# A change to a kernel

A Trainium2 kernel in raw Bass. Each change is traced through the code before it is run; then its result is given, and at the end why.

## The inputs

The reference program's inputs, by name, type and shape:

~~~text
x: float32 [8, 512, 256]
itok_B_0_7: int32 [8]
condB_tauraws: float32 [8]
cond_256: float32 [8, 64]
condB_bn2: float32 [8]
cond_1024: float32 [8, 256]
L0_cond_weight: float32 [8, 256, 256]
L0_cond_bias: float32 [8, 256]
L0_attn_Wq: float32 [256, 256]
L0_attn_Wk: float32 [256, 256]
L0_attn_Wv: float32 [256, 256]
L0_attn_Wo: float32 [256, 256]
L0_attn_G1: float32 [256, 16]
L0_attn_G2: float32 [16, 256]
L0_attn_gamma: float32 [256]
L0_attn_beta: float32 [256]
L0_attn_theta: float32 [16, 1, 16]
L0_cond2_tau_ctx: float32 []
L0_cond2_Wg: float32 [256, 512]
L0_cond2_bg: float32 [256]
L0_cond2_Wn1: float32 [64, 256]
L0_cond2_bn1: float32 [64]
L0_cond2_Wsoma: float32 [256, 256]
L0_cond2_bsoma: float32 [256]
L0_cond2_Wtemp: float32 [256, 256]
L0_cond2_btemp: float32 [256]
L0_cond2_Wout: float32 [256, 256]
L0_cond2_gamma: float32 [256]
L0_cond2_beta: float32 [256]
L0_ffn_w_gate: float32 [1024, 256]
L0_ffn_w_up: float32 [1024, 256]
L0_ffn_w_down: float32 [256, 1024]
~~~

## The kernel

This version passes the check below.

~~~python
import concourse.bass as bass
from concourse import mybir
from contextlib import ExitStack
import numpy as np
NB, NT, CH = 8, 512, 256
NJ = 4
P = 128
MAGIC = 12582912.0
WP = {}
_off = 0
for _n, _w in (("g1", 256), ("g2", 256), ("wo", 512), ("wg", 1024), ("wn1", 256), ("wsoma", 512), ("wtemp", 512),
               ("wout", 512), ("wn2", 8), ("bg", 2), ("bsoma", 2), ("btemp", 2), ("bn1", 1), ("taurow", 1)):
    WP[_n] = (_off, _off + _w)
    _off += _w
WPN = _off
BP = {}
_off = 0
for _n, _w in (("theta", 256), ("tau", 9), ("ga", 256), ("ba", 256), ("gc", 256), ("bc", 256), ("blend", 2048)):
    BP[_n] = (_off, _off + _w)
    _off += _w
BPN = _off
CP = {}
_off = 0
for _n, _w in (("ident", 128), ("mask", 128), ("diff", 128), ("smask", 256), ("ncol", 4), ("tail", 1), ("pexp", 512)):
    CP[_n] = (_off, _off + _w)
    _off += _w
CPN = _off
class Tok:
    def __init__(self, sem, value, at=0.0):
        self.sem, self.value, self.at = sem, value, at
class Queue:
    def __init__(self, sem, strict, lag):
        self.sem, self.strict, self.lag = sem, strict, lag
        self.rate = 2.1 if lag == 0.2 else 1.0
        self.count, self.items, self.seen, self.clock = 0, [], {}, 0.0
    def wait(self, *toks):
        for t in toks:
            if t is None:
                continue
            self.clock = max(self.clock, t.at)
            if self.seen.get(t.sem, 0) < t.value:
                self.seen[t.sem] = t.value
                self.items.append(lambda e, t=t: e.wait_ge(t.sem, t.value))
    def op(self, waits, *fns):
        if self.strict and self.count:
            self.wait(Tok(self.sem, self.count))
        self.wait(*waits)
        for f, cost in fns:
            self.clock += cost * self.rate
        for f, cost in fns[:-1]:
            self.items.append(f)
        self.count += 1
        last = fns[-1][0]
        self.items.append(lambda e: last(e).then_inc(self.sem, 1))
        return Tok(self.sem, self.count, self.clock + self.lag)
    def dma(self, waits, sem, value, fn):
        self.wait(*waits)
        self.items.append(lambda e: fn(e).then_inc(sem, 16))
        return Tok(sem, value, self.clock + 3.0)
class Bank:
    def __init__(self, ap):
        self.ap, self.free = ap, []
class Ring:
    def __init__(self, banks):
        self.banks = banks
    def take(self):
        b = min((b for b in self.banks if b.free is not None), key=lambda b: max([t.at for t in b.free], default=0.0))
        w, b.free = b.free, None
        return b, w
def build(nc, x, xT, condW, ids, wpack, wqkv, bpack, cpack, ffnw, out):
    f32, bf16, i32 = mybir.dt.float32, mybir.dt.bfloat16, mybir.dt.int32
    ALU = mybir.AluOpType
    ACT = mybir.ActivationFunctionType
    AX = mybir.AxisListType.X
    ctx = ExitStack()
    with ctx:
        def sb(name, shape, dt=f32):
            return ctx.enter_context(nc.sbuf_tensor(name, shape, dt))
        def sem(name):
            return ctx.enter_context(nc.semaphore(name))
        W = sb("W", [P, WPN])
        B = sb("B", [P, BPN])
        C = sb("C", [P, CPN])
        PX = C[0:32, CP["pexp"][0]:CP["pexp"][1]].rearrange("p (j t) -> p j t", j=4)
        IDS = sb("IDS", [1, NB], i32)
        WQ = sb("WQ", [P, 2, 1024])
        CS = sb("CS", [P, NJ, 512])
        L = sb("L", [P, 8, P])
        UBL = sb("UBL", [32, CH])
        END = sb("END", [P, 8])
        LA = sb("LA", [P, 16])
        ALC = sb("ALC", [P, 1])
        ONES = sb("ONES", [P, P])
        EPS = sb("EPS", [P, 2])
        HB = sb("HB", [P, 6])
        FW = sb("FW", [P, 3, 2048], bf16)
        WS = sb("WS", [P, 8])
        X = sb("X", [P, NJ, CH])
        XT = sb("XT", [P, 2, NT])
        CW = sb("CW", [P, 514])
        YT = sb("YT", [P, 2, NT])
        TH = sb("TH", [P, 2, 512])
        TG = sb("TG", [P, 3, CH])
        V = sb("V", [P, 2, 512])
        SQK = TH
        QP = sb("QP", [P, 2, 512])
        KP = sb("KP", [P, 2, 512])
        QT = sb("QT", [P, 2, 512])
        KT = sb("KT", [P, 2, 512])
        EB = sb("EB", [P, 4, 4, P])
        SS = sb("SS", [P, 2, CH])
        OT = sb("OT", [P, 2, 2, P])
        OG = sb("OG", [P, 2, CH])
        ON = OG
        BN = sb("BN", [P, 2, 6])
        MV = sb("MV", [P, 2, 2])
        RS = sb("RS", [P, 2, 2])
        X1 = sb("X1", [P, 3, NJ, CH])
        X1T = sb("X1T", [P, 2, 2, NT])
        CT = sb("CT", [P, 2, NT])
        WGT = sb("WGT", [P, 2, NT])
        GT = WGT
        H1 = sb("H1", [65, NT])
        MT = sb("MT", [P, 32])
        MOD = sb("MOD", [P, 2, NJ, 8])
        AP_ = sb("AP_", [P, NJ, 32])
        G = sb("G", [P, 2, NJ, CH])
        UB = sb("UB", [32, 2, CH])
        GD = sb("GD", [P, 2, 4, CH])
        SC1 = GD[:, 0, :, :].rearrange("p a b -> p (a b)")
        TT = sb("TT", [P, 2, NT])
        SM = sb("SM", [P, 2, NT])
        TP = sb("TP", [P, 2, NT])
        SG = TP
        BN2 = sb("BN2", [P, 4, 6])
        MV2 = sb("MV2", [P, 4, 2])
        RS2 = sb("RS2", [P, 4, 2])
        ZN = sb("ZN", [P, 4, CH])
        ZG = ZN
        ZM = ZN
        AM = sb("AM", [P, 8, 4])
        ZQ = sb("ZQ", [P, 4, CH], bf16)
        FT = sb("FT", [P, 2, 4])
        FH = sb("FH", [P, 1024])
        FS = FH
        HP = sb("HP", [P, 2, 1024])
        STG = HP[:, :, :].rearrange("p a b -> p (a b)")
        HM = sb("HM", [P, 1024], bf16)
        IDB = sb("IDB", [P, P], bf16)
        HQ = sb("HQ", [P, 2, 1024], bf16)
        banks = [ctx.enter_context(nc.psum_tensor(f"ps{i}", [P, 512], f32)) for i in range(8)]
        ring = Ring([Bank(b) for b in banks[:6]])
        TB = Bank(banks[6])
        SB = Bank(banks[7])
        pe, act, dve, pool, sp = (Queue(sem("s_" + n), n in ("act", "dve", "pool"), lag) for n, lag in (("pe", 0.25), ("act", 0.25), ("dve", 0.15), ("pool", 0.2), ("sp", 0)))
        s_w, s_b, s_c, s_i, s_f, s_u, s_q, s_b2, s_g = (sem("d" + n) for n in "wbcifuqBg")
        s_x = [sem(f"dx{i}") for i in range(NJ)]
        s_xt, s_cw = sem("dxt"), sem("dcw")
        s_o = [sem(f"do{i}") for i in range(12)]
        T = {}
        def got(*k):
            return T.get(k)
        def w_(n):
            return W[:, WP[n][0]:WP[n][1]]
        def b_(n):
            return B[:, BP[n][0]:BP[n][1]]
        def c_(n):
            return C[:, CP[n][0]:CP[n][1]]
        def size(a):
            n = 1
            for v in a.shape[1:]:
                n *= v
            return n
        def mm(o, l, r, start=True, stop=True):
            return (lambda e: e.matmul(o, l, r, start=start, stop=stop, skip_group_check=True),
                    size(r) * 0.42e-3 if r.dtype == bf16 else max(size(r) * 0.84e-3, size(l) * 1.1e-3))
        def tr(o, i):
            return lambda e: e.transpose(o, i, c_("ident")), 0.11
        def trb(o, i):
            return lambda e: e.transpose(o, i, IDB[:, :]), 0.06
        def half(bk):
            return bk.ap[:, :].bitcast(bf16)
        def af(o, i, f, bias=0.0, scale=1.0):
            return lambda e: e.activation(o, i, f, bias=bias, scale=scale), 0.1 + size(o) * 0.84e-3
        def el(o, fn):
            return fn, 0.08 + size(o) * 1.05e-3
        def tt(o, a, b, op):
            return el(o, lambda e: e.tensor_tensor(o, a, b, op))
        def ts(o, a, s1, op0, s2=None, op1=None):
            if op1 is None:
                return el(o, lambda e: e.tensor_scalar(o, a, s1, None, op0))
            return el(o, lambda e: e.tensor_scalar(o, a, s1, s2, op0, op1))
        def stt(o, a, s, b, op0, op1):
            return el(o, lambda e: e.scalar_tensor_tensor(o, a, s, b, op0, op1))
        def cp(o, a):
            return el(o, lambda e: e.tensor_copy(o, a))
        def rec(o, a):
            return el(o, lambda e: e.reciprocal(o, a))
        def red_(o, a, op, absolute=False):
            return el(a, lambda e: e.tensor_reduce(o, a, AX, op, apply_absolute_value=absolute))
        def ms(o, v):
            return el(o, lambda e: e.memset(o, v))
        def bst(o, a):
            return el(a, lambda e: e.bn_stats(o, a))
        def bag(o, a):
            return el(o, lambda e: e.bn_aggr(o, a))
        ident, mask = c_("ident"), c_("mask")
        t_i = sp.dma([], s_i, 16, lambda e: e.dma_start(IDS[:, :], ids))
        t_c = act.dma([], s_c, 16, lambda e: e.dma_start(C[:, :], cpack))
        t_b = act.dma([], s_b, 16, lambda e: e.dma_start(B[:, 0:BP["blend"][0]], bpack[0:BP["blend"][0]].partition_broadcast(P)))
        def load(b):
            v = 16 * (b + 1)
            def cw(e):
                r = e.value_load(IDS[0:1, b:b + 1], min_val=0, max_val=NB - 1)
                return e.dma_start(CW[:, :], condW[bass.ds(r, 1), :, :].rearrange("a p n -> (a p) n"))
            T["cw", b] = sp.dma([t_i, got("y", b - 1)], s_cw, v, cw)
            T["xt", b] = sp.dma([got("y", b - 1)], s_xt, v, lambda e: e.dma_start(XT[:, :, :], xT[b]))
        def load_x(b, j):
            T["x", b, j] = sp.dma([got("x1", 4 * (b - 1) + j)], s_x[j], 16 * (b + 1),
                                  lambda e: e.dma_start(X[:, j, :], x[b, :, j, :]))
        load(0)
        t_g = sp.dma([], s_g, 16, lambda e: e.dma_start(W[:, 0:512], wpack[:, 0:512]))
        t_wq = sp.dma([], s_q, 16, lambda e: e.dma_start(WQ[:, :, 0:768], wqkv))
        t_w = sp.dma([], s_w, 16, lambda e: e.dma_start(W[:, 512:], wpack[:, 512:]))
        for j in range(NJ):
            load_x(0, j)
        t_b2 = sp.dma([], s_b2, 16, lambda e: e.dma_start(B[:, BP["blend"][0]:], bpack[BP["blend"][0]:].partition_broadcast(P)))
        t_idb = dve.op([t_c], cp(IDB[:, :], c_("ident")))
        t_one = dve.op([], ms(ONES[:, :], 1.0))
        t_ap0 = dve.op([], ms(AP_[:, :, :], 0.0))
        t_v0 = dve.op([], ms(V[:, :, :], 0.0))
        t_h1 = dve.op([], ms(H1[64:65, :], 1.0))
        dve.op([], ms(EPS[:, 0:1], 4e-5))
        t_eps = dve.op([], ms(EPS[:, 1:2], -0.5))
        bk, fr = ring.take()
        g1, g2 = w_("g1")[0:16, :], w_("g2")[0:16, :]
        t1 = pe.op([t_g] + fr, *[mm(bk.ap[:, k * 256:(k + 1) * 256], g1[:, k * P:(k + 1) * P], g2) for k in range(2)])
        t_wg = act.op([t1], af(WQ[:, :, 768:1024], bk.ap[:, :].rearrange("p (k n) -> p k n", k=2), ACT.Copy))
        bk.free = [t_wg]
        TWO_PI = 6.283185307179586
        c1, c2 = 6.28125, 0.0019350051879882812
        c3 = TWO_PI - c1 - c2
        def rotation(j0, j1):
            n = (j1 - j0) * 256
            ang, red, rnd = STG[:, 0:n], STG[:, 1024:1024 + n], SC1[:, 0:n]
            t = None
            for j in range(j0, j1):
                t = dve.op([t_b, t_c, T.get(("cs", 0))], ts(ang[:, (j - j0) * 256:(j - j0 + 1) * 256], b_("theta"), c_("ncol")[:, j:j + 1], ALU.mult))
            t_s = T.get(("cs", 0))
            for cs, off in ((0, 0.25), (1, 0.0)):
                t = dve.op([t, t_s], ts(rnd, ang, 1.0 / TWO_PI, ALU.mult, off, ALU.add))
                t = dve.op([t], ts(rnd, rnd, MAGIC, ALU.add, MAGIC, ALU.subtract))
                t = dve.op([t], stt(red, rnd, -c1, ang, ALU.mult, ALU.add))
                t = dve.op([t], stt(red, rnd, -c2, red, ALU.mult, ALU.add))
                t = dve.op([t], stt(red, rnd, -c3, red, ALU.mult, ALU.add))
                t = dve.op([t], ts(red, red, off * TWO_PI, ALU.add, 3.1415925, ALU.min))
                t = dve.op([t], ts(red, red, -3.1415925, ALU.max))
                dst = CS[:, j0:j1, :].rearrange("p j (h c d) -> p j h c d", h=16, c=2)[:, :, :, cs, :]
                t_s = act.op([t], af(dst, red.rearrange("p (j h d) -> p j h d", j=j1 - j0, h=16), ACT.Sin))
            t = dve.op([t_s], ts(CS[:, j0:j1, :], CS[:, j0:j1, :], 0.5, ALU.mult))
            for j in range(j0, j1):
                T["cs", j] = t
        rotation(0, 1)
        t_half = dve.op([t_w], ts(HB[:, :], W[:, WP["bg"][0]:WP["bg"][0] + 6], 0.5, ALU.mult))
        bl = b_("blend").rearrange("p (d c) -> p d c", d=8)
        blc = b_("blend").rearrange("p (d c) -> p c d", d=8)
        def stream_tables():
            yield [("sqk", 0)]
            rotation(1, 4)
            yield [("rq", 0)]
            t0 = dve.op([], ms(LA[:, :], 0.0))
            t0 = dve.op([t_b], cp(LA[:, 0:9], b_("tau")))
            t0 = dve.op([t_w, t0], cp(LA[:, 9:10], w_("taurow")))
            p1, p2 = SC1[:, 0:16], SC1[:, 16:32]
            t1 = dve.op([t0, T["cs", 3]], stt(p1, LA[:, :], -1.0, LA[:, :], ALU.mult, ALU.max))
            t1 = act.op([t1], af(p2, p1, ACT.Exp, scale=-1.0))
            t1 = act.op([t1], af(p1, p2, ACT.Ln, bias=1.0))
            t1 = dve.op([t1], stt(LA[:, :], LA[:, :], 0.0, p1, ALU.max, ALU.add))
            t_la = dve.op([t1], ts(LA[:, :], LA[:, :], -1.0, ALU.mult))
            mx = STG[:, 0:256]
            t2 = dve.op([t_b2, T["cs", 3]], red_(mx, blc, ALU.max))
            t2 = dve.op([t2], tt(bl, bl, mx.unsqueeze(1).to_broadcast([P, 8, CH]), ALU.subtract))
            T["alc"] = act.op([t_la], af(ALC[:, :], LA[:, 8:9], ACT.Exp))
            for d in range(8):
                t1 = act.op([t_la, t_c], af(L[:, d, :], c_("diff"), ACT.Exp, scale=LA[:, d:d + 1]))
            T["end"] = act.op([t_la], af(END[:, :], LA[:, 0:8], ACT.Exp, scale=c_("tail")))
            T["px"] = act.op([t_la], af(PX[:, :, :], c_("pexp")[0:32, :].rearrange("p (j t) -> p j t", j=4), ACT.Exp,
                                        scale=LA[0:32, 9:10]))
            t2 = act.op([t2], af(bl, bl, ACT.Exp))
            T["L"] = dve.op([t1], tt(L[:, :, :], L[:, :, :], mask.unsqueeze(1).to_broadcast([P, 8, P]), ALU.mult))
            yield [("em", 1)]
            t2 = dve.op([t2], red_(mx, blc, ALU.add))
            t2 = dve.op([t2], rec(mx, mx))
            yield [("em", 2)]
            T["bl"] = dve.op([t2], tt(bl, bl, mx.unsqueeze(1).to_broadcast([P, 8, CH]), ALU.mult))
            T["ubl"] = None
            for j in range(NJ):
                T["ubl"] = act.dma([T["bl"]], s_u, 64,
                                   lambda e, j=j: e.dma_start(UBL[8 * j:8 * j + 8, :], B[0:1, BP["blend"][0]:BP["blend"][1]]
                                                              .rearrange("p (d c) -> p d c", d=8)))
        def ffn_weights():
            s = STG
            for n in range(3):
                yield ["bl"] if n == 0 else [("fw", n - 1)]
                td = sp.dma([T["bl"] if n == 0 else T["fw", n - 1]], s_f, 16 * (n + 1), lambda e, n=n: e.dma_start(s[:, :], ffnw[n]))
                T["wld", n] = td
                yield [("wld", n)]
                T["wsum", n] = dve.op([td], red_(WS[:, n:n + 1], s[:, :], ALU.add, True))
                yield [("wsum", n)]
                bk, fr = ring.take()
                t = pe.op([T["wsum", n], t_one] + fr, mm(bk.ap[:, 0:1], ONES[:, :], WS[:, n:n + 1]))
                T["ws", n] = t = dve.op([t], ts(WS[:, n:n + 1], bk.ap[:, 0:1], 1.0 / 262144, ALU.mult, 1e-5, ALU.max))
                bk.free = [t]
                t = dve.op([t], rec(WS[:, 3 + n:4 + n], WS[:, n:n + 1]))
                T["wq1", n] = t = dve.op([t], ts(s[:, :], s[:, :], WS[:, 3 + n:4 + n], ALU.mult, MAGIC, ALU.add))
                yield [("wq1", n)]
                T["wq2", n] = t = dve.op([t], ts(s[:, :], s[:, :], MAGIC + 1, ALU.min, MAGIC - 1, ALU.max))
                yield [("wq2", n)]
                T["fw", n] = dve.op([t], ts(FW[:, n, :], s[:, :], MAGIC, ALU.subtract))
            yield [("fw", 2)]
            t = dve.op([T["ws", 0], T["ws", 1]], stt(WS[:, 6:7], WS[:, 0:1], 0.5, WS[:, 1:2], ALU.mult, ALU.mult))
            T["ws", 3] = dve.op([T["ws", 0]], ts(WS[:, 7:8], WS[:, 0:1], 0.5, ALU.mult))
            T["ws", 4] = t
        NC = NB * NJ
        def N(*keys):
            return [k for k in keys if all(not isinstance(v, int) or v >= 0 for v in k[1:2])]
        def G_(*keys):
            return [T[k] for k in N(*keys)]
        def vheads(s):
            v = V[:, s, :]
            return bass.AP(v.tensor, v.offset, [list(v.ap[0]), [64, 8], [48, 2], [1, 16]])
        def vgroup(s, g):
            v = V[:, s, 128 * g:128 * g + 1]
            return bass.AP(v.tensor, v.offset, [list(v.ap[0]), [64, 2], [48, 2], [1, 16]])
        def stream_a():
            for b in range(NB):
                for o in range(2):
                    yield [("cw", b), ("xt", b)] + N(("proj", 4 * b - 1))
                    bk, fr = ring.take()
                    t = pe.op([T["cw", b], T["xt", b]] + fr,
                              *[mm(bk.ap[:, :], CW[:, h * 256 + o * P:h * 256 + (o + 1) * P], XT[:, h, :], h == 0, h == 1)
                                for h in range(2)])
                    ty = act.op([t] + G_(("proj", 4 * b - 1)), af(YT[:, o, :], bk.ap[:, :], ACT.Identity, bias=CW[:, 512 + o:513 + o]))
                    bk.free = [ty]
                T["y", b] = ty
                if b + 1 < NB:
                    load(b + 1)
                for j in range(NJ):
                    c = 4 * b + j
                    s, s3 = c % 2, c % 3
                    cols = slice(j * P, (j + 1) * P)
                    yield [("y", b)] + N(("rk", c - 2), ("rq", c - 2), ("og", c - 3), ("o", c - 2))
                    b1, f1 = ring.take()
                    b2, f2 = ring.take()
                    tp = pe.op([ty, t_wq, t_wg] + f1 + f2,
                               *[mm(bk.ap[:, :], YT[:, h, cols], WQ[:, h, n * 512:(n + 1) * 512], h == 0, h == 1)
                                 for n, bk in ((0, b1), (1, b2)) for h in range(2)])
                    T["proj", c] = tp
                    t1 = act.op([tp] + G_(("rk", c - 2), ("rq", c - 2)), af(TH[:, s, :], b1.ap[:, :], ACT.Tanh, scale=0.5))
                    T["tg", c] = act.op(G_(("og", c - 3)), af(TG[:, s3, :], b2.ap[:, 256:512], ACT.Tanh, scale=0.5))
                    T["v", c] = act.op([t_v0] + G_(("o", c - 2)), af(vheads(s), b2.ap[:, 0:256].rearrange("p (a w e) -> p a w e", a=8, w=2), ACT.Copy))
                    b2.free = [T["v", c]]
                    T["sqk", c] = tq = dve.op([t1], stt(SQK[:, s, :], TH[:, s, :], 1.0, b1.ap[:, :], ALU.add, ALU.mult))
                    b1.free = [tq]
                    yield [("sqk", c), ("cs", j)] + N(("qT", c - 2), ("smm", c - 2), ("kT", c - 2))
                    def rope(eng, dst, col, waits):
                        v = SQK[:, s, col:col + 256].rearrange("p (h d) -> p h d", h=16)
                        return eng.op(waits, tt(dst[:, s, :].rearrange("p (h c d) -> p h c d", h=16, c=2),
                                                v.unsqueeze(2).to_broadcast([P, 16, 2, 16]),
                                                CS[:, j, :].rearrange("p (h c d) -> p h c d", h=16, c=2), ALU.mult))
                    T["rk", c] = rope(pool, KP, 256, [tq, T["cs", j]] + G_(("kT", c - 2), ("smm", c - 2)))
                    T["rq", c] = rope(dve, QP, 0, [tq, T["cs", j]] + G_(("qT", c - 2)))
                    for nm, src, dst, rr in (("q", QP, QT, "rq"), ("k", KP, KT, "rk")):
                        yield [(rr, c)] + N(("e", c - 2), ("o", c - 2))
                        bk, fr = ring.take()
                        t = pe.op([T[rr, c], t_c] + fr, *[tr(bk.ap[:, g * P:(g + 1) * P], src[:, s, g * P:(g + 1) * P]) for g in range(4)])
                        T[nm + "T", c] = act.op([t] + G_(("e", c - 2), ("o", c - 2)), af(dst[:, s, :], bk.ap[:, :], ACT.Copy))
                        bk.free = [T[nm + "T", c]]
        def stream_b():
            for c in range(NC):
                j, s, s3 = c % 4, c % 2, c % 3
                yield [("qT", c), ("kT", c), ("v", c)] + N(("o", c - 1))
                eb = [ring.take() for _ in range(4)]
                te = pe.op([T["qT", c], T["kT", c]] + [w for _, fr in eb for w in fr],
                           *[mm(eb[i][0].ap[:, g * P:(g + 1) * P], KT[32 * i:32 * i + 32, s, g * P:(g + 1) * P],
                                QT[32 * i:32 * i + 32, s, g * P:(g + 1) * P]) for g in range(4) for i in range(4)])
                T["e", c] = te
                if j < NJ - 1:
                    t = pe.op([T["rk", c], T["v", c]] + G_(("ss", c - 1)),
                              *[mm(SB.ap[:, g * 64:(g + 1) * 64], KP[:, s, g * P:(g + 1) * P], vgroup(s, g),
                                   j == 0 and g == 0, g == 3) for g in range(4)])
                    T["smm", c] = t
                for i in range(4):
                    tm = dve.op([te] + G_(("o", c - 1)),
                                tt(EB[:, i, :, :], eb[i][0].ap[:, :].rearrange("p (g n) -> p g n", g=4),
                                   mask.unsqueeze(1).to_broadcast([P, 4, P]), ALU.mult))
                    eb[i][0].free = [tm]
                if j < NJ - 1:
                    T["ss", c] = dve.op([t] + G_(("o", c - 1)), tt(SS[:, s, :], SB.ap[:, 0:256], c_("smask"), ALU.mult))
                else:
                    T["ss", c] = T["ss", c - 1]
                T["em", c] = tm
                yield [("em", c)] + N(("wo", c - 2))
                bk, fr = ring.take()
                fns = []
                if j > 0:
                    fns += [mm(bk.ap[64 * (g % 2):64 * (g % 2) + 64, (g // 2) * P:(g // 2 + 1) * P],
                               SS[:, 1 - s, g * 64:(g + 1) * 64], QT[:, s, g * P:(g + 1) * P], g < 2, False) for g in range(4)]
                for w in range(2):
                    for p in range(8):
                        h = 2 * p + w
                        fns.append(mm(bk.ap[32 * (p % 4):32 * (p % 4) + 32, (p // 4) * P:(p // 4 + 1) * P],
                                      V[:, s, 64 * p + 32 * w:64 * p + 32 * w + 32], EB[:, h % 4, h // 4, :],
                                      j == 0 and w == 0 and p < 4, w == 1))
                to = pe.op([tm, T["v", c], T["qT", c]] + (G_(("ss", c - 1)) if j else []) + fr, *fns)
                T["o", c] = to
                if j == NJ - 1:
                    T["smm", c] = to
                T["ot", c] = act.op([to] + G_(("wo", c - 2)), af(OT[:, s, :, :], bk.ap[:, 0:256].rearrange("p (k n) -> p k n", k=2), ACT.Copy))
                bk.free = [T["ot", c]]
        def stream_c():
            wo = w_("wo").rearrange("p (k n) -> p k n", k=2)
            for c in range(NC):
                b, j, s = c // 4, c % 4, c % 2
                cols = slice(j * P, (j + 1) * P)
                yield [("o", c), ("x", b, j)]
                T["xb", c] = pool.op([T["x", b, j], t_b], tt(X[:, j, :], X[:, j, :], b_("ba"), ALU.add))
                yield [("ot", c), ("tg", c)] + N(("x1", c - 2))
                bk, fr = ring.take()
                T["wo", c] = t = pe.op([T["ot", c], t_w] + fr, *[mm(bk.ap[:, 0:256], OT[:, s, h, :], wo[:, h, :], h == 0, h == 1) for h in range(2)])
                T["og", c] = t = dve.op([t, T["tg", c]] + G_(("x1", c - 2)), stt(OG[:, s, :], TG[:, c % 3, :], 1.0, bk.ap[:, 0:256], ALU.add, ALU.mult))
                bk.free = [t]
                t = dve.op([t], bst(BN[:, s, :], OG[:, s, :]))
                t = dve.op([t] + G_(("on", c - 2)), bag(MV[:, s, :], BN[:, s, :]))
                t = pool.op([t, t_eps] + G_(("on", c - 2)), ts(RS[:, s, 0:1], MV[:, s, 1:2], EPS[:, 0:1], ALU.add))
                T["rs", c] = pool.op([t], tt(RS[:, s, 1:2], RS[:, s, 0:1], EPS[:, 1:2], ALU.pow))
                yield [("rs", c)] + N(("st", c - 12))
                T["on", c] = t = dve.op([T["rs", c]], ts(ON[:, s, :], OG[:, s, :], MV[:, s, 0:1], ALU.subtract, RS[:, s, 1:2], ALU.mult))
                t = pool.op([t, t_b], tt(ON[:, s, :], ON[:, s, :], b_("ga"), ALU.mult))
                T["x1", c] = t = pool.op([t, T["xb", c]] + G_(("st", c - 12)), tt(X1[:, b % 3, j, :], ON[:, s, :], X[:, j, :], ALU.add))
                if b + 1 < NB:
                    load_x(b + 1, j)
                yield [("x1", c)] + N(("gt", b - 2, 1), ("soma", b - 2, 1))
                bk, fr = ring.take()
                t = pe.op([t] + fr, *[tr(bk.ap[:, g * P:(g + 1) * P], X1[:, b % 3, j, g * P:(g + 1) * P]) for g in range(2)])
                T["x1t", c] = act.op([t] + G_(("gt", b - 2, 1), ("soma", b - 2, 1)),
                                     af(X1T[:, b % 2, :, cols], bk.ap[:, 0:256].rearrange("p (k n) -> p k n", k=2), ACT.Copy))
                bk.free = [T["x1t", c]]
        def stream_d():
            wn1 = w_("wn1").rearrange("p (k n) -> p k n", k=2)
            wg = w_("wg").rearrange("p (k n) -> p k n", k=4)
            wsoma = w_("wsoma").rearrange("p (k n) -> p k n", k=2)
            for b in range(NB):
                k = b % 2
                yield [("x1t", 4 * b + 3), "alc", "end"] + N(("wg", b - 1, 1), ("mod", b - 1))
                tx = T["x1t", 4 * b + 3]
                bk, fr = ring.take()
                t = pe.op([tx, t_w] + fr, *[mm(bk.ap[:, :], wn1[:, h, :], X1T[:, k, h, :], h == 0, h == 1) for h in range(2)])
                T["h1", b] = act.op([t, t_h1] + G_(("mod", b - 1)), af(H1[0:64, :], bk.ap[0:64, :], ACT.Gelu, bias=w_("bn1")[0:64, :]))
                bk.free = [T["h1", b]]
                for h in range(2):
                    T["ctx", b] = dve.op([tx, T["alc"]] + G_(("wg", b - 1, 1)), el(CT[:, h, :], lambda e, h=h, k=k: e.tensor_tensor_scan(
                        CT[:, h, :], ALC[:, 0:1].to_broadcast([P, NT]), X1T[:, k, h, :], 0.0, ALU.mult, ALU.add)))
                yield [("h1", b)] + N(("modv", b - 1), ("gd", 4 * (b - 2) + 3), ("u", b - 1))
                bk, fr = ring.take()
                T["mod", b] = t = pe.op([T["h1", b]] + fr, *[mm(bk.ap[:, j * 8:(j + 1) * 8], H1[0:65, j * P:(j + 1) * P], w_("wn2")[0:65, :]) for j in range(4)])
                t = act.op([t] + G_(("modv", b - 1)), af(MT[:, :], bk.ap[:, 0:32], ACT.Tanh, scale=0.5))
                bk.free = [t]
                T["modv", b] = tmod = dve.op([t] + G_(("gd", 4 * (b - 2) + 3), ("apd", b - 1)),
                                             ts(MOD[:, k, :, :], MT[:, :].rearrange("p (j d) -> p j d", j=4), 0.25, ALU.mult, 0.5, ALU.add))
                for j in range(NJ):
                    T["apd", b] = dve.op([tmod, T["end"], t_ap0] + G_(("u", b - 1)), tt(AP_[:, j, 8 * j:8 * j + 8], MOD[:, k, j, :], END[:, :], ALU.mult))
                for o in range(2):
                    yield [("ctx", b)] + N(("gtr", 4 * (b - 1) + 3))
                    bk, fr = ring.take()
                    T["wg", b, o] = t = pe.op([tx, T["ctx", b]] + fr,
                                              *[mm(bk.ap[:, :], wg[:, h, o * P:(o + 1) * P],
                                                   X1T[:, k, h, :] if h < 2 else CT[:, h - 2, :], h == 0, h == 3) for h in range(4)])
                    t = act.op([t, t_half] + G_(("gtr", 4 * (b - 1) + 3)), af(WGT[:, o, :], bk.ap[:, :], ACT.Tanh, bias=HB[:, o:o + 1], scale=0.5))
                    bk.free = [t]
                    T["gt", b, o] = dve.op([t], stt(GT[:, o, :], WGT[:, o, :], 1.0, X1T[:, k, o, :], ALU.add, ALU.mult))
                for o in range(2):
                    yield N(("sg", b - 1, 1))
                    bk, fr = ring.take()
                    T["soma", b, o] = t = pe.op([tx] + fr, *[mm(bk.ap[:, :], wsoma[:, h, o * P:(o + 1) * P], X1T[:, k, h, :], h == 0, h == 1) for h in range(2)])
                    T["sm", b, o] = act.op([t] + G_(("sg", b - 1, 1)), af(SM[:, o, :], bk.ap[:, :], ACT.Gelu, bias=w_("bsoma")[:, o:o + 1]))
                    bk.free = [T["sm", b, o]]
                for j in range(NJ):
                    yield [("gt", b, 1)] + N(("gd", 4 * (b - 2) + j), ("u", b - 2))
                    bk, fr = ring.take()
                    T["gtr", 4 * b + j] = t = pe.op([T["gt", b, 1]] + fr, *[tr(bk.ap[:, o * P:(o + 1) * P], GT[:, o, j * P:(j + 1) * P]) for o in range(2)])
                    T["g", 4 * b + j] = act.op([t] + G_(("gd", 4 * (b - 2) + j), ("u", b - 2)), af(G[:, k, j, :], bk.ap[:, 0:256], ACT.Copy))
                    bk.free = [T["g", 4 * b + j]]
                yield [("g", 4 * b + 3), ("apd", b), "ubl"] + N(("tmp", 4 * (b - 2) + 3))
                bk, fr = ring.take()
                T["u", b] = t = pe.op([T["apd", b]] + [T["g", 4 * b + j] for j in range(4)] + fr,
                                      *[mm(bk.ap[0:32, 0:256], AP_[:, j, :], G[:, k, j, :], j == 0, j == 3) for j in range(4)])
                T["ub", b] = dve.op([t, T["ubl"]] + G_(("tmp", 4 * (b - 2) + 3)), tt(UB[:, k, :], bk.ap[0:32, 0:256], UBL[:, :], ALU.mult))
                bk.free = [T["ub", b]]
        def stream_e():
            for c in range(NC):
                b, j = c // 4, c % 4
                k = b % 2
                bk = TB
                for q in range(2):
                    if q == 0:
                        yield [("g", c), ("modv", b), "bl"] + N(("tmpq", c - 1, q))
                    else:
                        yield N(("tmpq", c - 1, q), ("temp", b - 1, 1))
                    for d in range(4):
                        t = dve.op([T["g", c], T["modv", b], T["bl"]] + G_(("tmpq", c - 1, q)),
                                   stt(GD[:, q, d, :], bl[:, 4 * q + d, :], MOD[:, k, j, 4 * q + d:4 * q + d + 1], G[:, k, j, :], ALU.mult, ALU.mult))
                    T["gd", c] = T["gdq", c, q] = t
                    yield [("gdq", c, q)] + ([("ub", b)] if q else [])
                    fns = []
                    for o in range(2):
                        oc = slice(o * P, (o + 1) * P)
                        for d in range(4):
                            fns.append(mm(bk.ap[:, oc], GD[:, q, d, oc], L[:, 4 * q + d, :], q == 0 and o == 0 and d == 0, False))
                        if j and q:
                            fns.append(mm(bk.ap[:, oc], UB[0:8 * j, k, oc], PX[0:8 * j, j, :], False, False))
                    T["tmpq", c, q] = pe.op([T["gd", c], T["L"], T["px"]] + ([T["ub", b]] if q else bk.free), *fns)
                T["tmp", c] = T["tmpq", c, 1]
                T["tt", c] = act.op([T["tmp", c]] + G_(("temp", b - 1, 1)),
                                    af(TT[:, :, j * P:(j + 1) * P], bk.ap[:, 0:256].rearrange("p (k n) -> p k n", k=2), ACT.Copy))
                bk.free = [T["tt", c]]
        def stream_f():
            wtemp = w_("wtemp").rearrange("p (k n) -> p k n", k=2)
            wout = w_("wout").rearrange("p (k n) -> p k n", k=2)
            for b in range(NB):
                for o in range(2):
                    yield [("tt", 4 * b + 3), ("sm", b, o)] + N(("wout", 4 * (b - 1) + 3))
                    bk, fr = ring.take()
                    T["temp", b, o] = t = pe.op([T["tt", 4 * b + 3]] + fr, *[mm(bk.ap[:, :], wtemp[:, h, o * P:(o + 1) * P], TT[:, h, :], h == 0, h == 1) for h in range(2)])
                    t = act.op([t, t_half] + G_(("wout", 4 * (b - 1) + 3)), af(TP[:, o, :], bk.ap[:, :], ACT.Tanh, bias=HB[:, 4 + o:5 + o], scale=0.5))
                    bk.free = [t]
                    T["sg", b, o] = dve.op([t, T["sm", b, o]], stt(SG[:, o, :], TP[:, o, :], 1.0, SM[:, o, :], ALU.add, ALU.mult))
                for j in range(NJ):
                    c = 4 * b + j
                    s = c % 4
                    yield [("sg", b, 1)] + N(("ztr", c - 4))
                    bk, fr = ring.take()
                    T["wout", c] = t = pe.op([T["sg", b, 1]] + fr, *[mm(bk.ap[:, 0:256], SG[:, h, j * P:(j + 1) * P], wout[:, h, :], h == 0, h == 1) for h in range(2)])
                    T["zc", c] = act.op([t] + G_(("ztr", c - 4)), af(ZN[:, s, :], bk.ap[:, 0:256], ACT.Copy))
                    bk.free = [T["zc", c]]
                    t = dve.op([T["zc", c]], bst(BN2[:, s, :], ZN[:, s, :]))
                    t = dve.op([t] + G_(("zn", c - 4)), bag(MV2[:, s, :], BN2[:, s, :]))
                    t = pool.op([t, t_eps] + G_(("zn", c - 4)), ts(RS2[:, s, 0:1], MV2[:, s, 1:2], EPS[:, 0:1], ALU.add))
                    T["rs2", c] = pool.op([t], tt(RS2[:, s, 1:2], RS2[:, s, 0:1], EPS[:, 1:2], ALU.pow))
        def stream_g():
            for c in range(NC):
                s, a = c % 4, c % 8
                yield [("rs2", c), ("zc", c)] + N(("fin", c - 8))
                T["zn", c] = t = dve.op([T["zc", c], T["rs2", c]], ts(ZN[:, s, :], ZN[:, s, :], MV2[:, s, 0:1], ALU.subtract, RS2[:, s, 1:2], ALU.mult))
                t = dve.op([t], tt(ZG[:, s, :], ZN[:, s, :], b_("gc"), ALU.mult))
                t = dve.op([t], tt(ZG[:, s, :], ZG[:, s, :], b_("bc"), ALU.add))
                t = dve.op([t] + G_(("fin", c - 8)), red_(AM[:, a, 0:1], ZG[:, s, :], ALU.max, True))
                t = dve.op([t], ts(AM[:, a, 1:2], AM[:, a, 0:1], 1e-5, ALU.max, 1.0 / 127, ALU.mult))
                t = dve.op([t], rec(AM[:, a, 2:3], AM[:, a, 1:2]))
                T["zm", c] = t = dve.op([t], ts(ZM[:, s, :], ZG[:, s, :], AM[:, a, 2:3], ALU.mult, MAGIC, ALU.add))
        def stream_g2():
            for c in range(NC):
                s = c % 4
                yield [("zm", c)] + N(("gu", c - 4))
                bk, fr = ring.take()
                T["ztr", c] = t = pe.op([T["zm", c]] + fr, *[tr(bk.ap[:, g * P:(g + 1) * P], ZM[:, s, g * P:(g + 1) * P]) for g in range(2)])
                T["zq", c] = act.op([t] + G_(("gu", c - 4)), af(ZQ[:, c % 4, :], bk.ap[:, 0:256], ACT.Copy, bias=-MAGIC))
                bk.free = [T["zq", c]]
        def stream_h():
            wgt = FW[:, 0, :].rearrange("p (k n) -> p k n", k=2)
            wup = FW[:, 1, :].rearrange("p (k n) -> p k n", k=2)
            for c in range(NC):
                s, a = c % 2, c % 8
                for n in range(2):
                    nc_ = slice(n * 512, (n + 1) * 512)
                    yield [("zq", c), ("ws", 3), ("fw", 2)] + N(("fin", c - 2), ("hm", c - 2), ("hp", c - 1, n))
                    if n == 0:
                        tf0 = dve.op([T["zm", c], T["ws", 3]] + G_(("fin", c - 2)), tt(FT[:, s, 0:1], AM[:, a, 1:2], WS[:, 7:8], ALU.mult))
                        tf = dve.op([], stt(AM[:, a, 3:4], AM[:, a, 1:2], AM[:, a, 1:2], WS[:, 6:7], ALU.mult, ALU.mult))
                    b1, f1 = ring.take()
                    b2, f2 = ring.take()
                    t = pe.op([T["zq", c], T["fw", 0], T["fw", 1]] + f1 + f2,
                              *[mm(bk.ap[:, :], ZQ[:, c % 4, h * P:(h + 1) * P], w[:, h, nc_], h == 0, h == 1)
                                for bk, w in ((b1, wgt), (b2, wup)) for h in range(2)])
                    T["gu", c] = t
                    t = act.op([t, tf0] + G_(("hp", c - 1, n)), af(FH[:, nc_], b1.ap[:, :], ACT.Tanh, scale=FT[:, s, 0:1]))
                    t = dve.op([t], stt(FS[:, nc_], FH[:, nc_], 1.0, b1.ap[:, :], ALU.add, ALU.mult))
                    b1.free = [t]
                    T["hp", c, n] = t = dve.op([t, T["fw", 2]] + G_(("hm", c - 2)), tt(HP[:, s, nc_], FS[:, nc_], b2.ap[:, :], ALU.mult))
                    b2.free = [t]
                yield [("hp", c, 1)] + N(("htr", c - 1))
                t = dve.op([t], red_(FT[:, s, 1:2], HP[:, s, :], ALU.max, True))
                t = dve.op([t, tf], ts(FT[:, s, 1:2], FT[:, s, 1:2], AM[:, a, 3:4], ALU.mult, 1e-5, ALU.max))
                t = dve.op([t], rec(FT[:, s, 2:3], FT[:, s, 1:2]))
                t = dve.op([t], ts(FT[:, s, 2:3], FT[:, s, 2:3], AM[:, a, 3:4], ALU.mult, 127.0, ALU.mult))
                T["fq", c] = dve.op([T["ws", 2], t], ts(FT[:, s, 3:4], FT[:, s, 1:2], WS[:, 2:3], ALU.mult, 1.0 / 127, ALU.mult))
                t = pool.op([t], ts(HP[:, s, :], HP[:, s, :], FT[:, s, 2:3], ALU.mult, MAGIC, ALU.add))
                T["hm", c] = pool.op([t] + G_(("htr", c - 1)), ts(HM[:, :], HP[:, s, :], -MAGIC, ALU.add, 1.0, ALU.mult))
        def stream_i():
            wdn = FW[:, 2, :].rearrange("p (k n) -> p k n", k=8)
            for c in range(NC):
                b, j, s = c // 4, c % 4, c % 2
                yield [("hm", c)] + N(("dn", c - 2))
                for n in range(2):
                    bk, fr = ring.take()
                    T["htr", c] = t2 = pe.op([T["hm", c]] + fr, *[trb(half(bk)[:, g * P:(g + 1) * P], HM[:, n * 512 + g * P:n * 512 + (g + 1) * P]) for g in range(4)])
                    T["hq", c] = th = act.op([t2] + G_(("dn", c - 2)), af(HQ[:, s, n * 512:(n + 1) * 512], half(bk)[:, 0:512], ACT.Copy))
                    bk.free = [th]
                yield [("hq", c)]
                bk, fr = ring.take()
                T["dn", c] = t = pe.op([T["hq", c], T["fw", 2]] + fr, *[mm(bk.ap[:, 0:256], HQ[:, s, i * P:(i + 1) * P], wdn[:, i, :], i == 0, i == 7) for i in range(8)])
                T["fin", c] = t = dve.op([t, T["fq", c]] + [T["x1t", c]], stt(X1[:, b % 3, j, :], bk.ap[:, 0:256], FT[:, s, 3:4], X1[:, b % 3, j, :], ALU.mult, ALU.add))
                bk.free = [t]
                T["st", c] = sp.dma([t], s_o[c % 12], 16 * (c // 12 + 1), lambda e, b=b, j=j: e.dma_start(out[b, j], X1[:, b % 3, j, :]))
        def stream_w():
            yield from ffn_weights()
        streams = [[g(), None] for g in (stream_i, stream_h, stream_g2, stream_g, stream_f, stream_e, stream_d, stream_c, stream_b, stream_a, stream_w, stream_tables)]
        for g in streams:
            g[1] = next(g[0])
        while streams:
            best = None
            for n, g in enumerate(streams):
                if g[1] is not None and any(k not in T for k in g[1]):
                    continue
                ready = max([T[k].at for k in g[1] or []], default=0.0)
                start = max(ready, pe.clock)
                cost = (start, n)
                if best is None or cost < best[0]:
                    best = (cost, g)
            assert best is not None, [g[1] for g in streams]
            g = best[1]
            try:
                g[1] = next(g[0])
            except StopIteration:
                streams.remove(g)
        sp.wait(*[T["st", c] for c in range(20, 32)])
        act.wait(Tok(s_u, 64))
        block = ctx.enter_context(nc.Block())
        @block.sync
        def _(e):
            for f in sp.items:
                f(e)
        @block.gpsimd
        def _(e):
            for f in pool.items:
                f(e)
        @block.vector
        def _(e):
            for f in dve.items:
                f(e)
        @block.scalar
        def _(e):
            for f in act.items:
                f(e)
        @block.tensor
        def _(e):
            for f in pe.items:
                f(e)
def _cols(a, k):
    a = np.asarray(a)
    return np.ascontiguousarray(a.reshape(k, P, -1).transpose(1, 0, 2).reshape(P, -1))
def _pad(a):
    a = np.asarray(a)
    o = np.zeros((P, a.shape[1]), a.dtype)
    o[:a.shape[0]] = a
    return o
def _wide(a):
    o = np.zeros((a.shape[0], P), a.dtype)
    o[:, :a.shape[1]] = a
    return o
def _constants():
    p, f = np.arange(P)[:, None], np.arange(P)[None, :]
    pe = np.zeros((P, NJ, P), np.float32)
    for r in range(32):
        for J in range(NJ):
            pe[r, J] = np.maximum(128 * (J - r // 8 - 1) + np.arange(P) + 1, 0)
    parts = {
        "ident": np.eye(P), "mask": (f >= p) * 1.0, "diff": np.maximum(f - p, 0),
        "smask": (p // 32 == (np.arange(256)[None, :] % 64) // 16) * 1.0,
        "ncol": p + 128 * np.arange(4)[None, :], "tail": 127 - p, "pexp": pe.reshape(P, 512),
    }
    return np.concatenate([np.asarray(parts[n], np.float32) for n in CP], axis=1)
def kernel(**inputs):
    import concourse.bacc as _bacc
    from concourse import mybir as _mybir
    from concourse.bass_utils import run_bass_kernel_spmd as _run
    a = {n: np.asarray(v) for n, v in inputs.items()}
    x = a["x"]
    cwt = a["L0_cond_weight"].transpose(0, 2, 1).reshape(8, 2, P, 256).transpose(0, 2, 1, 3).reshape(8, P, 512)
    cwb = a["L0_cond_bias"].reshape(8, 2, P).transpose(0, 2, 1)
    wp = {
        "wo": _cols(a["L0_attn_Wo"], 2), "wg": _cols(a["L0_cond2_Wg"].T, 4), "wn1": _cols(_wide(a["L0_cond2_Wn1"].T), 2),
        "wsoma": _cols(a["L0_cond2_Wsoma"].T, 2), "wtemp": _cols(a["L0_cond2_Wtemp"].T, 2),
        "wout": _cols(a["L0_cond2_Wout"].T, 2), "g1": _pad(a["L0_attn_G1"].T), "g2": _pad(a["L0_attn_G2"]),
        "wn2": _pad(np.concatenate([a["cond_256"].T, a["condB_bn2"][None, :]], axis=0)),
        "bg": _cols(a["L0_cond2_bg"][:, None], 2), "bsoma": _cols(a["L0_cond2_bsoma"][:, None], 2),
        "btemp": _cols(a["L0_cond2_btemp"][:, None], 2), "bn1": _pad(a["L0_cond2_bn1"][:, None]),
        "taurow": _pad(np.tile(a["condB_tauraws"], 4)[:, None]),
    }
    bp = {"theta": a["L0_attn_theta"], "tau": np.concatenate([a["condB_tauraws"], a["L0_cond2_tau_ctx"].reshape(1)]),
          "ga": a["L0_attn_gamma"], "ba": a["L0_attn_beta"], "gc": a["L0_cond2_gamma"], "bc": a["L0_cond2_beta"],
          "blend": a["cond_1024"]}
    arrays = {
        "x": x.reshape(8, 4, P, 256).transpose(0, 2, 1, 3),
        "xT": x.transpose(0, 2, 1).reshape(8, 2, P, 512).transpose(0, 2, 1, 3),
        "condW": np.concatenate([cwt, cwb], axis=2),
        "ids": a["itok_B_0_7"].reshape(1, 8),
        "wpack": np.concatenate([wp[n] for n in WP], axis=1),
        "wqkv": np.concatenate([a["L0_attn_Wq"], a["L0_attn_Wk"], a["L0_attn_Wv"]], axis=1).reshape(2, P, 768).transpose(1, 0, 2),
        "bpack": np.concatenate([bp[n].reshape(-1) for n in BP]),
        "cpack": _constants(),
        "ffnw": np.stack([_cols(a["L0_ffn_w_gate"].T, 2), _cols(a["L0_ffn_w_up"].T, 2), _cols(a["L0_ffn_w_down"].T, 8)]),
    }
    arrays = {n: np.ascontiguousarray(v) for n, v in arrays.items()}
    nc = _bacc.Bacc("TRN2", target_bir_lowering=False, num_devices=1)
    args = [nc.dram_tensor(n, v.shape, _mybir.dt.from_np(v.dtype), kind="ExternalInput").ap() for n, v in arrays.items()]
    o = nc.dram_tensor("out", (8, 4, P, 256), _mybir.dt.float32, kind="ExternalOutput").ap()
    build(nc, *args, o)
    r = _run(nc, [arrays], core_ids=[0])
    return np.asarray(r.results[0]["out"]).reshape(8, 512, 256)
~~~

## The check

Each version is built for the chip and then run in the instruction-level simulator with its race detector on. The run must end, and the outputs must be finite and agree with the reference within bounds. A version can fail by a data race, a semaphore race, a deadlock, NaN or inf, wrong values, a read of memory that it has not written, or a refusal by the build. The simulator fills memory that was never written with NaN and refuses most reads of bytes that still belong to an earlier tile.

## Change 1, to the kernel above

~~~diff
--- before.py
+++ after.py
@@ -624,7 +624,7 @@
                     continue
                 ready = max([T[k].at for k in g[1] or []], default=0.0)
                 start = max(ready, pe.clock)
-                cost = (start, n)
+                cost = (max(start, pe.clock + 1.0), -n)
                 if best is None or cost < best[0]:
                     best = (cost, g)
             assert best is not None, [g[1] for g in streams]
~~~

### Trace

1. One hunk, in the stream picker of `build`. `cost = (start, n)` becomes `cost = (max(start, pe.clock + 1.0), -n)`. It names no buffer, bank or semaphore, but sets the order in which generator steps append instructions. Indices are `stream_i` 0, `stream_h` 1, `stream_g2` 2, `stream_g` 3, `stream_f` 4, `stream_e` 5, `stream_d` 6, `stream_c` 7, `stream_b` 8, `stream_a` 9, `stream_w` 10, `stream_tables` 11.

2. Meaning: any step ready within 1.0 of `pe.clock` ties, and `-n` picks the highest index. Upstream streams now win; previously `stream_e` beat `stream_d` on equal `start`.

3. Can the new order deadlock? A step runs only when its keys are in `T`, and each `Tok` waited on was appended earlier. Append order is therefore a topological order of all queues. Keys are never removed, so preferring another ready stream cannot make a key unreachable. Closed.

4. Can `Ring.take` find no bank? `stream_b` takes 4 of 6, `stream_a` and `stream_h` take 2, and each sets `.free` before its next yield. No bank is held across a yield. `TB` stays with `stream_e`, `SB` with `stream_b`. Same-bank handovers carry the last reader's token. Closed.

5. Setup scratch: `STG` is shared by `rotation`, `mx`, `ffn_weights` and `HP`. The weight stream starts on `"bl"`, and `stream_h` starts on `("fw", 2)` and waits for it before writing `HP`. `SC1` overlays `GD[:, 0]`, and `stream_e` requires `"bl"`, appended after the last `SC1` use. Closed.

6. Rotating buffers: V, QT and KT wait for `o c-2`; SS and EB wait for `o c-1`; X1 waits for `st c-12`. X1T waits for `gt b-2` and `soma b-2`; UB waits for `tmp 4(b-2)+3`, whose key exists only after q=1. These keys stand for all readers of their data. Closed.

7. Does any key appear before its last reader is appended? `T["gd", c] = T["gdq", c, q] = t` runs for q=0 as well as q=1. After q=0 the key `("gd", c)` exists, though the q=1 reads of `MOD[:, k, j, 4 * q + d]` have not been appended.

8. The user of that key is `stream_d`: `yield [("h1", b)] + N(("modv", b - 1), ("gd", 4 * (b - 2) + 3), ("u", b - 1))`, then the write of `MOD[:, k, :, :]`. For b=2, k=0 it needs `("gd", 3)`, h1 of batch 2, `("modv", 1)` and `("u", 1)`. `("u", 1)` has no batch -1 requirement, so none demands `gdq 3,1`.

9. Suppose `stream_d` is parked there when `stream_e` appends c=3, q=0. `stream_e` then needs `("gdq", 3, 0)`, with the same time as `("gd", 3)`. Costs tie in the first field; -6 beats -5. `stream_d` appends the new `modv` before q=1. Under the old key, 5 beat 6 and `stream_e` also won the tie after its matmuls, so q=1 was appended first.

10. Do waits repair it? The `modv` write waits for the q=0 token. DVE is one strict queue, each op preceded by a wait on the previous one, so there is no race: q=1 for c=3 reads `MOD[:, 0, 3, 4:8]` holding batch 2 values. Batches differ in `x`, so `GD`, `TT` and `out[0, 3]` become finite but wrong.

11. Is the parking reached? Batches 0 to 2 never meet `st c-12`, so attention is not held back before chunk 12. With the cost constants an upstream chunk takes roughly 8 of PE and 5 to 6 of DVE; weight quantisation and tables add tens more on DVE at high priority. `stream_e` starts after batch 0's `g 0` and `bl`, and needs seven half-chunks for c=3, q=0 and an eighth for q=1. It progresses in PE stalls, about one or two halves per chunk, over about seven chunks. Parking, or arrival between the halves, is plausible but not certain from hand estimates.

12. Correction on the scope of step 9: later batches are less exposed. `x1 4b+3` needs `st 4(b-3)+3`, and `stream_e` outranks f through i, so it has probably finished batch b-2 by then. The G overwrite has the same early key, but the `modv` gate precedes it; the first exposure is b=2.

13. Ranking: deadlock, bank and slot suspicions close. One fault remains, an early `gd` key formerly protected by the stream tie order. It depends on the estimated clocks, and upstream preference pushes towards it. The forecast is wrong values through an overwritten `MOD`, with real doubt about whether `stream_e` falls that far behind.

Verdict before the run: it gives wrong values (chance of passing: 40 in 100).

### Result

The version failed with a data race.

~~~text
RaceCondition: Single-core race (core 0)
WRITE(ZQ) without proper synchronization with prior op READ(ZQ) which is PE instruction #1272, but this WRITE is only synchronized with PE instructions through #1255.
Prior Instruction I-7828 :  PE Matmult out=[dt.float32@ps2_set:[[512, 128], [1, 512]]] in=[dt.bfloat16@FW_set+2560:[[6144, 128], [1, 512]], dt.bfloat16@ZQ_set+768:[[1024, 128], [1, 128]]] start_tensor_calc=True stop_tensor_calc=False tile_size=(128, 128) tile_position=(0, 0) 
Current Instruction I-5192 : ACT Activation wait:S[s_pe]>=221 out=[dt.bfloat16@ZQ_set+768:[[1024, 128], [1, 256]]] in=[dt.float32@ps5_set:[[512, 128], [1, 256]], -12582912, 1, 0] func=ActivationFunctionType.Copy  update:S[s_act]++1
~~~

## Trying a fix

The ACT write at `ZQ_set+768` fills slot 3; the unfinished PE read uses `FW_set+2560`, which is 2048 + 512: `wup`, h=0, n=1. `stream_h` sets `T["gu", c] = t` for n=0 as well, then yields before n=1. In that gap `stream_g2` finds `("gu", c - 4)` and waits on the n=0 token only. The new `cost` line, with `-n`, lets `stream_g2` (2) beat `stream_h` (1) there. The key must first appear with the n=1 token, which covers both halves on in-order PE; mending it there keeps the new preference. Step 7's `gd` key has the same shape, but `stream_d` has already passed `("sg", b - 2, 1)`, hence both halves of batch b-2, so it needs no edit.

~~~diff
--- before.py
+++ after.py
@@ -583,5 +583,6 @@
                               *[mm(bk.ap[:, :], ZQ[:, c % 4, h * P:(h + 1) * P], w[:, h, nc_], h == 0, h == 1)
                                 for bk, w in ((b1, wgt), (b2, wup)) for h in range(2)])
-                    T["gu", c] = t
+                    if n:
+                        T["gu", c] = t
                     t = act.op([t, tf0] + G_(("hp", c - 1, n)), af(FH[:, nc_], b1.ap[:, :], ACT.Tanh, scale=FT[:, s, 0:1]))
                     t = dve.op([t], stt(FS[:, nc_], FH[:, nc_], 1.0, b1.ap[:, :], ALU.add, ALU.mult))
~~~

The ZQ rewrite can now be appended only after both halves of chunk c-4, and its wait counts the n=1 matmuls. No cycle arises: n=1 needs zq of its own chunk and hp of the previous one, never the later ZQ write. No buffer or semaphore is added. The other rotating keys read as complete or gated. The remaining risk is a second early key that the first race hid, exposed by the new order. Chance of passing: 89 in 100.

The patched version passed the check.

The run confirms that publishing `gu` with the n = 1 token is enough for the check under the changed order; the patched version was not run on a chip. The patch cures the fault: the added order is needed, and the `cost` line stays. It gives up only the early rewrite of a ZQ slot between the halves. No run tested the `gd` key alone; publishing it only at q = 1, with the matmuls of `stream_e` waiting on `T["gdq", c, q]` instead, would make it independent of the `sg` gate.

## Why change 1 failed

The rule comes from the code: a reuse token must cover the last reader. Before the change the early key stood there too; the earlier `start`, or the lower index on an equal one, put the n = 1 matmuls of `stream_h` first, an order that no key enforced. The Trainium skill's architecture overview says engines run in parallel and unsynchronised access is a real hazard, so a chip could compute the earlier chunk's gate or up products from later `ZQ` values.

The trace in hindsight. Step 6 went wrong in closing the rotating buffers: its list omits ZQ, and no step examined the ZQ hand-over between `stream_g2` and `stream_h`. Step 7 then found the very pattern, a key assigned in a loop with a yield before the last reader, but applied it only to `gd`; step 13 counts "One fault". Searching the other keys waited on for reuse would have shown `T["gu", c] = t` inside `for n in range(2)`, with the yield at the loop's top.

The `gd` suspicion does not hold. Step 8 says of the requirements that "none demands `gdq 3,1`", but it reads one yield alone. Before `stream_d` reaches batch 2 it passes the `soma` steps of batch 1, whose `yield N(("sg", b - 1, 1))` asks for `("sg", 0, 1)`. `stream_f` sets that key after `("tt", 3)`, which `stream_e` sets after both halves of c = 3. The tie of step 9 therefore cannot arise, and the same gate covers the later batches. The parking that step 11 calls plausible and the exposure that step 12 puts at b=2 do not exist, and step 13 is wrong that the tie order was what protected `gd`. The patched version leaves `gd` as it was and passes.

To carry over. When a change alters the order in which such generator streams are interleaved, list every key that is first set before its buffer's last reader is appended, such as one assigned more than once with a yield between the assignments, and check that each buffer-reuse wait is ordered after every reader of the old data, not only after an earlier one. Before calling such a key a fault, follow the waiting stream's earlier yields too: one of them may already demand the last reader.
